# A change to a kernel

A Trainium2 kernel in Tile. Each change is traced through the code before it is run; then its result is given, and at the end why.

## The inputs

The reference program's inputs, by name, type and shape:

~~~text
x: float32 [8, 128, 36, 36]
L0_conv_c0: float32 [1, 128, 1, 1]
L0_conv_w_x: float32 [128, 128, 1, 1]
L0_conv_b_x: float32 [128]
L0_conv_w_qx: float32 [128, 128, 3, 3]
L0_conv_w_qc: float32 [128, 128, 3, 3]
L0_conv_w_kx: float32 [128, 128, 3, 3]
L0_conv_w_kc: float32 [128, 128, 3, 3]
L0_conv_w_vx: float32 [128, 128, 3, 3]
L0_conv_w_vc: float32 [128, 128, 3, 3]
L0_conv_w_z: float32 [128, 256, 1, 1]
L0_conv_b_z: float32 [128]
L0_conv_w_n: float32 [128, 256, 1, 1]
L0_conv_b_n: float32 [128]
L0_conv_w_h: float32 [128, 384, 1, 1]
L0_conv_b_h: float32 [128]
L0_conv_w_o: float32 [128, 128, 1, 1]
L0_conv_b_o: float32 [128]
L1_attn_mask: bool [4, 512]
L1_attn_Wq: float32 [128, 128]
L1_attn_bq: float32 [128]
L1_attn_Wk: float32 [128, 128]
L1_attn_bk: float32 [128]
L1_attn_w: float32 [128]
L1_attn_bw: float32 [1]
L1_ffn_gate_w: float32 [64, 128]
L1_ffn_gate_b: float32 [64]
L1_ffn_weight1: float32 [64, 129, 512]
L1_ffn_weight2: float32 [64, 513, 128]
~~~

## The kernel

This version passes the check below. Parts that the changes do not touch are left out, as marked.

~~~python
from collections import deque
from contextlib import ExitStack
import concourse.bass as bass
import concourse.tile as tile
from concourse import mybir
from concourse.masks import make_identity
from concourse._compat import with_exitstack
F32 = mybir.dt.float32
AF = mybir.ActivationFunctionType
ALU = mybir.AluOpType
AX = mybir.AxisListType
NB, C, H, W = 8, 128, 36, 36
N = H * W
HV, WV = H - 2, W - 2
HW = W // 2
D = HV * WV
CH = 432
NCH = N // CH
RC = H // NCH
T = 108
NT = N // T
TPC = CH // T
KT = [(j, min(128, N - j)) for j in range(0, N, 128)]
NKT = len(KT)
REM = KT[-1][1]
DT = 116
DTILES = [(o, min(DT, D - o)) for o in range(0, D, DT)]
NDT = len(DTILES)
KROWS = [(0, 12), (12, 11), (23, 11)]
G = 32
E, HID, O = 64, 512, 128
NHC = HID // 128
EG = 4
NGR = E // EG
NF = 8
FIVES = 4 * 5 * (NF // 2)
SLOTS = []
for m in range(NF // 2):
    for i in range(2):
        half = (m + i) % 2
        SLOTS.append((m, [slice(64 * half + 32 * h, 64 * half + 32 * h + 32) for h in range(2)]))
    SLOTS.append((NF // 2 + m, [slice(64 * h, 64 * h + 64) for h in range(2)]))
NP = len(SLOTS)
IN_TURN = [m + i for m in range(NF // 2) for i in (0, NF // 2)]
LAG = 3
SHIFT = 6.5
DVE_PAIRS = (1, 4, 7, 10)
MORE_PAIRS = (3, 9)
TURNS = (2, 5, 8, 11)
NEXT_AT = {k: IN_TURN[i : i + 2] for k, i in zip(TURNS, (1, 3, 5, 7))}
PACE = 400
HALVES = [slice(0, 64), slice(64, 128)]
REM_BANKS = [[(q + i, rows) for i in range(2) for rows in HALVES] for q in (0, 2)]
REM_BANKS.append([(NF // 2 + i, slice(0, 128)) for i in range(4)])
REM_SLOTS = [REM_BANKS[:2], REM_BANKS[2:]]
@with_exitstack
# ... lines 57 to 84 left out
):
    nc = tc.nc
    mm = nc.tensor.matmul
    ctx.enter_context(tc.manual_schedule())
    const = ctx.enter_context(tc.tile_pool(name="const", bufs=1))
    small = ctx.enter_context(tc.tile_pool(name="small", bufs=3))
    dram = ctx.enter_context(
        tc.tile_pool(name="dram", bufs=1, space=bass.MemoryType.DRAM)
    )
    def loaded(ap, name, pool=const, tag=None):
        t = pool.tile(list(ap.shape), F32, tag=tag or name, name=name)
        nc.sync.dma_start(t, ap)
        return t
    kd = [dram.tile([NKT, 128, NF * 128], F32, tag=f"kd{b % 2}", name=f"kd{b}") for b in range(NB)]
    tokd = [dram.tile([N, C], F32, tag=f"tokd{b % 2}", name=f"tokd{b}") for b in range(NB)]
    t2d = [dram.tile([C, N], F32, tag=f"t2d{b}", name=f"t2d{b}") for b in range(NB)]
    gd = [dram.tile([E, N], F32, tag=f"gd{b}", name=f"gd{b}") for b in range(NB)]
    pooled_s = const.tile([128, E * NB + 32 - NB], F32, tag="pooled", name="pooled")
    nc.gpsimd.memset(pooled_s[:, E * NB :], 0.0)
    pooled = pooled_s[:, : E * NB].rearrange("p (e b) -> p e b", b=NB)
    ident = const.tile([128, 128], F32, tag="ident", name="ident")
    make_identity(nc, ident)
    with ExitStack() as loop, ExitStack() as score:
        def pool(name, bufs, stack=loop, side="left", space=bass.MemoryType.SB):
            return stack.enter_context(
                tc.tile_pool(name=name, bufs=bufs, side=side, space=space)
            )
        big = pool("big", 8, ctx)
        etp = pool("etp", NKT + 1, ctx)
        one = pool("one", 1, ctx)
        chunks = pool("chunks", 8)
        two = pool("two", 2)
        kfp = pool("kfp", 3, score, "right")
        kstp = pool("kstp", 3, score, "right")
        qfp = pool("qfp", NF + 1, score, "right")
        lp = pool("lp", 2, score, "right")
        rpp = pool("rpp", 3, score, "right")
        acc = pool("acc", 2, score, "right")
        ps_d = pool("ps_d", 2, score, "right", bass.MemoryType.PSUM)
        ps_n = pool("ps_n", 4, space=bass.MemoryType.PSUM)
        def big_tile(name):
            return big.tile([128, NT * 128], F32, tag="big", name=name)
        def chunk_tile(name):
            return chunks.tile([128, CH], F32, tag="chunk", name=name)
        def aux(name):
            return ps_n.tile([128, 512], F32, tag="n", name=name)
        xs = {}
        def load_x(b):
            xs[b] = big_tile(f"x{b}")
            nc.sync.dma_start(xs[b][:, :N], x[b])
        raw_taps, turned_taps = {}, {}
        def load_raw_taps(w, name):
            h = big_tile(name)[:, : 12 * C].rearrange("p (y j c) -> p y j c", y=3, j=4)
            g = w.rearrange("i (y x) o -> i y x o", x=3)
            g1 = chunk_tile("g1")[:, : 3 * C].rearrange("p (y c) -> p y c", y=3)
            nc.sync.dma_start(h[:, :, 0, :], g[:, :, 0, :])
            nc.sync.dma_start(h[:, :, 3, :], g[:, :, 2, :])
            nc.sync.dma_start(g1, g[:, :, 1, :])
            raw_taps[name] = (h, g1)
# ... lines 144 to 146 left out
        load_raw_taps(w_k, "wk_t")
        w_in = [loaded(w, "w_in", chunks, "chunk") for w in (wq1, wk1)]
        load_raw_taps(w_v, "wv_t")
        load_raw_taps(w_q, "wq_t")
# ... lines 151 to 158 left out
        bw_s = const.tile([128, 1], F32, tag="bw", name="bw_s")
        nc.sync.dma_start(bw_s, bw.to_broadcast([128, 1]))
        gw_s = loaded(gate_w, "gate_w")
        gb_s = loaded(gate_b, "gate_b")
        eps = const.tile([128, 1], F32, tag="eps", name="eps")
        nc.gpsimd.memset(eps, 1e-5)
        ones = const.tile([128, 128], F32, tag="ones", name="ones")
        nc.gpsimd.memset(ones, 1.0)
        gavg = const.tile([C, C], F32, tag="gavg", name="gavg")
        gavg3 = gavg.rearrange("p (g r) -> p g r", r=C // G)
# ... lines 169 to 177 left out
        pairs = const.tile([128, 2, 2], F32, tag="pairs", name="pairs")
# ... lines 179 to 183 left out
        by_key = const.tile([128, 2, REM], F32, tag="by_key", name="by_key")
        for s in range(2):
            nc.vector.tensor_reduce(
                by_key[:, s, :], ident.rearrange("p (b m) -> p m b", m=REM), AX.X, ALU.add
            )
        xpad = one.tile([C, H + 2, W + 2], F32, tag="xpad", name="xpad")
        nc.gpsimd.memset(xpad, 0.0)
        xwin = one.tile([C, 4, (H + 2) * HW], F32, tag="xwin", name="xwin")
        for r in (0, H + 1):
            nc.gpsimd.memset(xwin[:, :, r * HW : (r + 1) * HW], 0.0)
        hb = const.tile([C, 1], F32, tag="hb", name="hb")
        def context():
# ... lines 196 to 202 left out
            vc = small.tile([C, 1], F32, tag="vc", name="vc")
# ... lines 204 to 209 left out
        LNEXP = "natural_log_exp_and_others"
        nc.scalar.preload_act_table_set(LNEXP)
        def rsqrt(dst, var):
            nc.scalar.activation(dst, var, AF.Ln, bias=eps[: var.shape[0]])
            nc.scalar.activation(dst, dst, AF.Exp, scale=-0.5)
        TAKE = (False, 0)
        def step(rest=1):
            return (False, rest)
        def matmuls(rest=0):
            return (True, rest)
        behind = [0]
        def bmm(out, lhsT, rhs, **kw):
            behind[0] += max(out.free_size(), 128) + 20
            mm(out, lhsT, rhs, **kw)
        def turned_to(out, in_, identity):
            behind[0] += 148
            nc.tensor.transpose(out, in_, identity)
# ... lines 227 to 249 left out
        def turn_taps(name, eng):
            h, g1 = raw_taps[name]
            half = chunk_tile("half")[:, : 3 * C].rearrange("p (y c) -> p y c", y=3)
            eng.tensor_add(half, h[:, :, 0, :], h[:, :, 3, :])
            eng.tensor_scalar(half, half, 0.5, None, ALU.mult)
            eng.tensor_scalar(g1, g1, 0.5, None, ALU.mult)
            eng.tensor_add(h[:, :, 1, :], half, g1)
            eng.tensor_sub(h[:, :, 2, :], half, g1)
            turned_taps[name] = dram.tile([C, 12 * C], F32, tag=name, name=f"{name}_d")
            nc.sync.dma_start(turned_taps[name], h.rearrange("p y j c -> p (y j c)"))
        def load_taps(name):
            if name in raw_taps:
                return raw_taps.pop(name)[0]
            t = big_tile(name)[:, : 12 * C]
            nc.sync.dma_start(t, turned_taps[name])
            return t.rearrange("p (y j c) -> p y j c", y=3, j=4)
        taps = {}
        def normal(b):
# ... lines 268 to 273 left out
            st = small.tile([C, NCH, 6], F32, tag="gn_st", name="gn_st")
# ... lines 275 to 277 left out
            mv = small.tile([C, 2], F32, tag="gn_mv", name="gn_mv")
# ... lines 279 to 283 left out
            gm = small.tile([C, 1], F32, tag="gm", name="gm")
            nc.vector.tensor_copy(gm, pm[:, :1])
            dev = small.tile([C, 1], F32, tag="dev", name="dev")
# ... lines 287 to 294 left out
            rs = small.tile([C, 1], F32, tag="gn_rs", name="gn_rs")
# ... lines 296 to 305 left out
            bxn = small.tile([C, 1], F32, tag="bxn", name="bxn")
# ... lines 307 to 327 left out
        def grid(t, width):
            return t.rearrange("p (a b) -> p a b", b=width)
        def conv_keys(b):
            k = convolved["k"] = big_tile("k0")
            if b == 0:
                taps["k"] = load_taps("wk_t")
            for r0, nr in KROWS:
                yield from conv_turns(
                    taps["k"], (r0, nr), 1, grid(k[:, r0 * WV : (r0 + nr) * WV], WV), True
                )
        def tanh_parts(h):
            def exp():
                nc.scalar.activation(h, h, AF.Exp, scale=2.0)
            def log():
                nc.scalar.activation(h, h, AF.Ln, bias=ones[:, 0:1])
            def share():
                nc.scalar.activation(h, h, AF.Exp, scale=-1.0)
                nc.gpsimd.tensor_scalar(h, h, -2.0, 1.0, ALU.mult, ALU.add)
            return exp, log, share
# ... lines 347 to 390 left out
                def total(j):
                    n = DTILES[j][1]
                    of = ex[0] if j == 1 else tot
                    nc.gpsimd.tensor_add(tot[:n], of[:n], ex[j][:n])
# ... lines 395 to 458 left out
        def signs():
            sign = big_tile("sign")[:, : NF * 128]
            nc.gpsimd.memset(sign, 0.0)
            for n, first, half in ((5, 0, sign[:, : NF * 64]), (6, FIVES, sign[:, NF * 64 :])):
                groups = NF * 64 >> n
                for r in range(n):
                    v = half.rearrange("p (g h b l) -> p g h b l", g=groups, b=2, l=2**r)
                    for bit, value in ((0, -1.0), (1, 1.0)):
                        w = v[:, :, :, bit, :]
# ... lines 468 to 472 left out
            return sign
        feat = {}
        def features(sign):
            for name, wt_s in zip(("a_q", "a_k"), w_in):
                tp = aux("w_t")
                nc.tensor.transpose(tp[:, :C], wt_s, ident)
                yield
                wT = chunk_tile("wT")[:, :C]
                nc.vector.tensor_copy(wT, tp[:, :C])
                yield
                a = const.tile([C, NF * 128], F32, tag=name, name=name)
                for o in range(0, NF * 128, 512):
                    pa = aux("pa")
                    mm(pa, wT, sign[:, o : o + 512], start=True, stop=True)
                    yield
                    nc.vector.tensor_copy(a[:, o : o + 512], pa)
                feat[name] = a
            wb = small.tile([128, 2], F32, tag="wb", name="wb")
            nc.vector.tensor_copy(wb[:, 0:1], w1_s)
            nc.vector.tensor_add(wb[:, 1:2], bq_s, bk_s)
            yield
            pcs = aux("pcs")
            for q in range(NF):
                mm(pcs[:, 2 * q : 2 * q + 2], sign[:, q * 128 : (q + 1) * 128], wb,
                   start=True, stop=True)
            yield
            cs_s = const.tile([128, NF], F32, tag="cs", name="cs_s")
            fb_s = const.tile([128, NF], F32, tag="fb", name="fb_s")
            pcs2 = pcs[:, : 2 * NF].rearrange("p (q t) -> p q t", t=2)
            nc.vector.tensor_copy(cs_s, pcs2[:, :, 0])
            nc.vector.tensor_scalar(fb_s, pcs2[:, :, 1], -SHIFT, None, ALU.add)
            absw = small.tile([128, 1], F32, tag="absw", name="absw")
            nc.vector.tensor_scalar(absw, w1_s, -1.0, None, ALU.mult)
            nc.vector.tensor_tensor(absw, absw, w1_s, ALU.max)
            yield
            psw = aux("psw")
            mm(psw[:, :1], ones, absw, start=True, stop=True)
            yield
            eb_s = const.tile([128, 1], F32, tag="eb", name="eb_s")
            nc.vector.tensor_sub(eb_s, bw_s, psw[:, :1])
            feat.update(cs_s=cs_s, fb_s=fb_s, eb_s=eb_s)
        prepared, made = {}, set()
        def tokens(b):
            r = xs.pop(b)
            tok = big_tile("tok")[:, : NKT * C].rearrange("p (t c) -> p t c", c=C)
            st = small.tile([128, NKT, 6], F32, tag="ln_st", name="ln_st")
            mv = small.tile([128, NKT, 2], F32, tag="ln_mv", name="ln_mv")
            nc.gpsimd.memset(mv, 1.0)
            yield matmuls(2)
            for g in range(0, NKT, 4):
                tp = aux("tpl")
                some = list(range(g, min(g + 4, NKT)))
                for t in some:
                    o, n = KT[t]
                    turned_to(
                        tp[:n, (t - g) * C : (t - g + 1) * C], r[:, o : o + n], ident
                    )
                yield TAKE
                full = sum(KT[t][1] == 128 for t in some)
                nc.vector.tensor_copy(
                    tok[:, g : g + full, :],
                    tp[:, : full * C].rearrange("p (t c) -> p t c", c=C),
                )
                for t in some[full:]:
                    n = KT[t][1]
                    nc.vector.tensor_copy(tok[:n, t, :], tp[:n, (t - g) * C : (t - g + 1) * C])
                yield matmuls()
            full = N // 128
# ... lines 541 to 545 left out
            for t, (o, n) in enumerate(KT):
                nc.vector.bn_stats(st[:n, t, :], tok[:n, t, :])
                nc.vector.bn_aggr(mv[:n, t, :], st[:n, t, :])
                if t % 2 == 1:
                    yield step()
            yield step(1)
            rs = small.tile([128, NKT], F32, tag="ln_rs", name="ln_rs")
            rsqrt(rs, mv[:, :, 1])
            xh = big_tile("xh")[:, : NKT * (C + 1)].rearrange("p (t c) -> p t c", c=C + 1)
            nc.gpsimd.memset(xh[:, :, C : C + 1], 1.0)
            yield matmuls(1)
            for g in range(0, NKT, 2):
                tp = aux("tpn")
                some = list(range(g, min(g + 2, NKT)))
                for t in some:
                    o, n = KT[t]
                    turned_to(tp[:n, (t - g) * C : (t - g + 1) * C], r[:, o : o + n], ident)
                yield TAKE
                behind[0] += 250 * len(some)
                for t in some:
                    n = KT[t][1]
                    nc.vector.tensor_scalar(
                        xh[:n, t, :C], tp[:n, (t - g) * C : (t - g + 1) * C],
                        mv[:n, t, 0:1], rs[:n, t : t + 1], ALU.subtract, ALU.mult,
                    )
                yield matmuls()
            xT = big_tile("xT")[:, :N]
            yield matmuls(2)
            for g in range(0, NKT, 4):
                tp = aux("tpc")
                some = list(range(g, min(g + 4, NKT)))
                for t in some:
                    o, n = KT[t]
                    turned_to(
                        tp[:, (t - g) * 128 : (t - g) * 128 + n], xh[:n, t, :C], ident[:n, :n]
                    )
                yield TAKE
                lo, hi = KT[g][0], KT[some[-1]][0] + KT[some[-1]][1]
                nc.vector.tensor_copy(xT[:, lo:hi], tp[:, : hi - lo])
                yield matmuls()
            xr = two.tile([128, C + 1], F32, tag="xr", name="xr")
            for i in range(TPC):
                nc.sync.dma_start(xr[32 * i : 32 * i + REM], xh[:REM, NKT - 1, :])
            prepared[b] = (xh, xT, xr)
        def first_tokens(c, hp):
            r = xs[0][:, :N]
            if c == 0:
                xh = big_tile("xh")[:, : NKT * (C + 1)].rearrange("p (t c) -> p t c", c=C + 1)
                nc.gpsimd.memset(xh[:, :, C : C + 1], 1.0)
                xr = two.tile([128, C + 1], F32, tag="xr", name="xr")
                prepared[0] = (xh, big_tile("xT")[:, :N], xr)
            xh, xT, xr = prepared[0]
            cols = slice(c * CH, (c + 1) * CH)
            for part in tanh_parts(hp[:, cols]):
                yield step(1)
                part()
            yield matmuls(2)
            po = aux("po0")
            bmm(po[:, :CH], wo_s, hp[:, cols], start=True, stop=True)
            yield TAKE
            nc.vector.scalar_tensor_tensor(
                r[:, cols], po[:, :CH], bo_s, r[:, cols], ALU.add, ALU.add
            )
            yield matmuls(1)
            for some in ([(0, 1, 2)], [(3, 4, 5)], [(6, 7, 8), (9, 10)])[c]:
                tp = aux("tpl")
                for i, t in enumerate(some):
                    o, n = KT[t]
                    turned_to(tp[:n, i * C : (i + 1) * C], r[:, o : o + n], ident)
                yield TAKE
                tok = chunk_tile("tok")[:, : 3 * C].rearrange("p (t c) -> p t c", c=C)
                st = small.tile([128, 3, 6], F32, tag="ln_st", name="ln_st")
                mv = small.tile([128, 3, 2], F32, tag="ln_mv", name="ln_mv")
                full = sum(KT[t][1] == 128 for t in some)
                if full < len(some):
                    nc.vector.memset(mv, 1.0)
                nc.vector.tensor_copy(
                    tok[:, :full, :], tp[:, : full * C].rearrange("p (t c) -> p t c", c=C)
# ... lines 624 to 633 left out
                for i, t in enumerate(some):
                    n = KT[t][1]
                    nc.vector.bn_stats(st[:n, i, :], tok[:n, i, :])
                    nc.vector.bn_aggr(mv[:n, i, :], st[:n, i, :])
                yield step(1)
                rs = small.tile([128, 3], F32, tag="ln_rs", name="ln_rs")[:, : len(some)]
                rsqrt(rs, mv[:, : len(some), 1])
                yield step(1)
                for i, t in enumerate(some):
                    n = KT[t][1]
                    nc.vector.tensor_scalar(
                        xh[:n, t, :C], tok[:n, i, :], mv[:n, i, 0:1], rs[:n, i : i + 1],
                        ALU.subtract, ALU.mult,
                    )
                yield matmuls(1)
# ... lines 649 to 660 left out
        def keys(b, tiles):
            xT = prepared[b][1]
            yield matmuls(1)
            for t in tiles:
                o, n = KT[t]
                first = (b, t) == (0, order[0])
                if first:
                    kf_of[0] = kfp.tile([128, NF, 128], F32, tag="kf", name="kf")
                for q0 in (0, NF // 2):
# ... lines 670 to 677 left out
                    else:
                        ks = kstp.tile([128, NF // 2, 128], F32, tag="ks", name="ks")
# ... lines 680 to 693 left out
        def query_block(b, c, q, qf):
            xT = prepared[b][1]
            pq = aux("pq1")
            bmm(pq[:, :CH], feat["a_q"][:, q * 128 : (q + 1) * 128], xT[:, c * CH : (c + 1) * CH],
               start=True, stop=True)
            yield TAKE
            nc.scalar.activation(qf[:, 0, :], pq[:, :CH], AF.Exp, bias=feat["fb_s"][:, q : q + 1])
            nc.gpsimd.tensor_scalar(
                qf[:, 1, :], qf[:, 0, :], feat["cs_s"][:, q : q + 1], None, ALU.mult
            )
            yield matmuls()
        attended = {}
        early = {}
        def attend_early(b, c, es):
            xh, _, xr = prepared[b]
            held = [chunk_tile("sums") for _ in range(TPC // 2)]
            for i in range(TPC):
                at = (i % 2) * (C + 1)
                sums = early[i] = held[i // 2][:T, at : at + C + 1]
                for some in (order[:5], order[6 : NKT - 2] + order[5:6]):
# ... lines 714 to 716 left out
                    if some[0] == order[0]:
                        nc.vector.tensor_copy(sums, pa)
                    else:
                        nc.vector.tensor_add(sums, pa, sums)
                    yield matmuls()
        def weigh(pa, i, some, es, xh, xr):
            for j in some:
                if j < NKT - 1:
                    e, v = es[j][:, i * T : (i + 1) * T], xh[:, j, :]
                else:
                    rows = slice(32 * i, 32 * i + REM)
                    e, v = es[j][rows, :T], xr[rows]
                bmm(pa, e, v, start=(j == some[0]), stop=(j == some[-1]))
        def attend(b, c, es):
            xh, _, xr = prepared[b]
            if c == 0:
                t2 = big_tile("t2").rearrange("p (t c) -> p t c", c=128)
                mv = two.tile([T, NT, 2], F32, tag="t2_mv", name="t2_mv")
                attended[b] = (t2, mv)
            t2, mv = attended[b]
            own = range(c * TPC, (c + 1) * TPC)
            for at in own:
                nc.sync.dma_start(t2[:T, at, :], tokd[b][at * T : (at + 1) * T])
            for i, at in enumerate(own):
                if i in early:
                    parts, sums = (order[NKT - 2 :],), early[i]
                else:
                    parts = (range(6), range(6, NKT))
                    sums = two.tile([T, C + 1], F32, tag="sums", name="sums")
# ... lines 746 to 753 left out
                inv = small.tile([T, 1], F32, tag="inv", name="inv")
                nc.vector.reciprocal(inv, pa[:, C : C + 1])
                nc.vector.scalar_tensor_tensor(
                    t2[:T, at, :], pa[:, :C], inv, t2[:T, at, :], ALU.mult, ALU.add
                )
                st = small.tile([T, 6], F32, tag="t2_st", name="t2_st")
                nc.vector.bn_stats(st, t2[:T, at, :])
                nc.vector.bn_aggr(mv[:, at, :], st)
                yield matmuls()
            if c == NCH - 1:
                prepared.pop(b)
            if b == NB - 1:
                yield from gate_logits(b, [c])
        def gating(b):
            yield from gate_logits(b, range(NCH))
            yield from gate_tokens(b)
        logits = {}
        def gate_logits(b, chunks):
            t2, mv = attended[b]
            if b not in logits:
                logits[b] = (
                    big_tile("probs")[:E, :N],
                    small.tile([E, NCH], F32, tag="mx", name="mx"),
                )
            pr, mx = logits[b]
            tiles = range(chunks[0] * TPC, (chunks[-1] + 1) * TPC)
            yield step(2)
            rs = small.tile([T, len(tiles)], F32, tag="t2_rs", name="t2_rs")
            rsqrt(rs, mv[:, tiles[0] : tiles[-1] + 1, 1])
            yield matmuls()
            def turned(c, name):
                tp = aux("tp2")
                for j in range(TPC):
                    turned_to(tp[:, j * T : (j + 1) * T], t2[:T, c * TPC + j, :], ident[:T, :T])
                return tp, chunk_tile(name)
            for c in chunks:
                tp, tt = turned(c, "t2T")
                yield TAKE
                nc.vector.tensor_copy(tt, tp[:, :CH])
                nc.sync.dma_start(t2d[b][:, c * CH : (c + 1) * CH], tt)
                yield matmuls(1)
                for j0 in range(0, TPC, 2):
                    tp = aux("tp3")
                    for j in (j0, j0 + 1):
                        turned_to(tp[:T, j * C : (j + 1) * C], tt[:, j * T : (j + 1) * T], ident)
                    yield TAKE
                    behind[0] += 500
                    for j in (j0, j0 + 1):
                        t = c * TPC + j
                        nc.vector.tensor_scalar(
                            t2[:T, t, :], tp[:T, j * C : (j + 1) * C],
                            mv[:, t, 0:1], rs[:, t - tiles[0] : t - tiles[0] + 1],
                            ALU.subtract, ALU.mult,
                        )
                    yield matmuls()
            for c in chunks:
                tp, xc = turned(c, "xc")
                yield TAKE
                nc.vector.tensor_copy(xc, tp[:, :CH])
                yield matmuls(2)
                pg = aux("pg")
                bmm(pg[:E, :CH], gw_s, xc, start=True, stop=True)
                yield TAKE
                nc.vector.tensor_scalar(
                    pr[:, c * CH : (c + 1) * CH], pg[:E, :CH], gb_s, None, ALU.add, ALU.max,
                    accum_out=mx[:, c : c + 1],
                )
                yield matmuls()
        def gate_tokens(b):
            t2, _ = attended.pop(b)
            pr, mx = logits.pop(b)
            nm = small.tile([E, 1], F32, tag="nm", name="nm")
            yield step()
            nc.vector.tensor_reduce(nm, mx, AX.X, ALU.max, negate=True)
            yield step(2)
            top = small.tile([E, 8], F32, tag="top", name="top")
            inv = small.tile([E, 1], F32, tag="ginv", name="ginv")
            tot = small.tile([E, NCH], F32, tag="tot", name="tot")
            gt = big_tile("gt")[:E, :N]
            if b == NB - 1:
                nc.scalar.activation(pr, pr, AF.Exp, bias=nm, accum_out=tot[:, 0:1])
                nc.vector.reciprocal(inv, tot[:, 0:1])
                nc.scalar.activation(pr, pr, AF.Copy, scale=inv)
                nc.vector.max(out=top, in_=pr)
                nc.vector.match_replace(out=gt, in_to_replace=top, in_values=pr, imm_value=0.0)
                nc.vector.tensor_sub(gt, pr, gt)
            else:
                parts = [slice(c * CH, (c + 1) * CH) for c in range(NCH)]
                tops = gt[:, : NCH * 8].rearrange("p (c k) -> p c k", k=8)
                for c, cols in enumerate(parts):
                    nc.scalar.activation(
                        pr[:, cols], pr[:, cols], AF.Exp, bias=nm, accum_out=tot[:, c : c + 1]
                    )
                    yield step()
                yield step()
                nc.vector.tensor_reduce(inv, tot, AX.X, ALU.add)
                nc.vector.reciprocal(inv, inv)
                for cols in parts:
                    yield step()
                    nc.gpsimd.tensor_scalar(pr[:, cols], pr[:, cols], inv, None, ALU.mult)
                for c, cols in enumerate(parts):
                    yield step()
                    nc.vector.max(out=tops[:, c, :], in_=pr[:, cols])
                nc.vector.max(out=top, in_=gt[:, : NCH * 8])
                yield step()
                nc.vector.match_replace(out=gt, in_to_replace=top, in_values=pr, imm_value=0.0)
                for cols in parts:
                    yield step()
                    nc.gpsimd.tensor_sub(gt[:, cols], pr[:, cols], gt[:, cols])
            nc.sync.dma_start(gd[b], gt)
            yield matmuls(3)
            half = NT // 2
            gT = []
            for g in range(2):
                tp = aux("tpg")
                for j in range(half):
                    t = g * half + j
                    turned_to(
                        tp[:T, j * E : (j + 1) * E], gt[:, t * T : (t + 1) * T], ident[:E, :E]
                    )
                yield TAKE
                gT.append(chunk_tile("gT")[:T, : half * E].rearrange("p (t e) -> p t e", e=E))
                nc.vector.tensor_copy(
                    gT[g], tp[:T, : half * E].rearrange("p (t e) -> p t e", e=E)
                )
                yield matmuls(g)
            pp = aux("ppool")
            for t in range(NT):
                bmm(pp[:, :E], t2[:T, t, :], gT[t // half][:, t % half, :],
                    start=(t == 0), stop=(t == NT - 1))
            yield TAKE
            nc.vector.tensor_copy(pooled[:, :, b], pp[:, :E])
            yield matmuls()
        res = []
        w1s, w2s, ffn_bias = {}, {}, []
        def first_weights():
            t = one.tile(list(xwin.shape), F32, tag="xwin", name="w0").rearrange(
                "p j n -> p (j n)"
            )
            w1s[0] = t[:, : EG * HID].rearrange("p (e h) -> p e h", e=EG)
            nc.sync.dma_start(w1s[0], weight1[:EG, :128, :].rearrange("e d h -> d e h"))
            b1_s = t[:E, EG * HID : (EG + 1) * HID]
            nc.sync.dma_start(b1_s, weight1[:, 128, :])
            b2_s = t[:, (EG + 1) * HID : (EG + 1) * HID + O]
            for h in range(2):
                nc.sync.dma_start(b2_s[E * h : E * (h + 1)], weight2[:, HID, :])
            ffn_bias.extend((b1_s, b2_s))
        def residuals(n):
            for b in range(n):
                res.append(big_tile("res")[:, :N])
                nc.sync.dma_start(res[b], t2d[b])
                yield step()
        def drain(*gens):
            for g in gens:
                for _ in g:
                    pass
        order = list(range(NKT - 1))
        order.insert(5, NKT - 1)
        units = [(b, c, j) for b in range(NB) for c in range(NCH) for j in order]
        slots = []
        for u, (b, c, j) in enumerate(units):
            slots += [(u, k) for k in range(len(REM_SLOTS) if j == NKT - 1 else NP)]
        kf_of, qf_of, lq_of, live = {}, {}, {}, {}
        def banks(u, k):
            return 2 if units[u][2] < NKT - 1 else len(REM_SLOTS[k])
        group_of, ends = [], set()
        for p, (u, k) in enumerate(slots):
            rem = units[u][2] == NKT - 1
            alone = not rem and k % 3 == 0
            first = alone or (k == 0 if rem else k % 3 == 1)
            group_of.append((p, 0) if first else (group_of[-1][0], banks(u, k - 1)))
            if alone or not first:
                ends.add(p)
        def prefetch(u):
            if u < len(units) and u not in kf_of:
                b, c, j = units[u]
                assert (b, j) in made
                n = 128 if j < NKT - 1 else 32
                kf = kfp.tile([128, NF, 128], F32, tag="kf", name="kf")
                nc.sync.dma_start(
                    kf[:, :, :n], kd[b][j].rearrange("p (q t) -> p q t", t=128)[:, :, :n]
                )
                kf_of[u] = kf
        def new_block(b, c, q):
            qf = qfp.tile([128, 2, CH], F32, tag="qf", name="qf")
            qf_of[b, c, q] = qf
            return query_block(b, c, q, qf)
# ... lines 941 to 953 left out
        def denominators(p):
# ... lines 955 to 957 left out
            d = ps_d.tile([128, 2, 512], F32, tag="d", name="d")
# ... lines 959 to 961 left out
            if g == p:
                alone = p in ends
                lq_of[g] = lp.tile(
# ... lines 965 to 971 left out
        def numerators(p):
            ns = [ps_n.tile([128, 512], F32, tag="n", name="n") for _ in range(banks(*slots[p]))]
            products(*slots[p], 1, ns)
            return [ps[:, :CH] for ps in ns]
        def ends_chunk(u):
            return units[u][2] == order[-1]
        def ending(u):
            return nc.vector if u == len(units) - 1 else nc.gpsimd
        def terms(p, ns):
# ... lines 981 to 985 left out
            if not rem and (k in DVE_PAIRS or k in MORE_PAIRS and ends_chunk(u)):
                if k == DVE_PAIRS[0]:
                    live["d"] = acc.tile([128, CH], F32, tag="accd", name="accd")
# ... lines 989 to 996 left out
            else:
                rp = rpp.tile([128, 2, CH], F32, tag="rp", name="rp")
# ... lines 999 to 1004 left out
                elif k == 2:
                    live["p"] = acc.tile([128, 2, CH], F32, tag="accp", name="accp")
# ... lines 1007 to 1011 left out
        def sums(u):
            s = live.pop("p")
            ending(u).tensor_add(s[:, 0, :], s[:, 0, :], s[:, 1, :])
            d = live.pop("d")
            ending(u).tensor_add(d, s[:, 0, :], d)
            return d
        es = {}
        def exps(p, u, d):
            b, c, j = units[u]
            while urgent and (b, c) != (0, 0) and len(es.get((b, c), ())) == 1:
                urgent.run(p)
            e = etp.tile([128, CH], F32, tag="e", name="e")
            nc.scalar.activation(e[:, : d.shape[-1]], d, AF.Exp, bias=feat["eb_s"])
            es.setdefault((b, c), {})[j] = e
            if (b, c) == (NB - 1, NCH - 1) and len(es[b, c]) == NKT - 2:
                urgent.append(attend_early(b, c, es[b, c]))
            if len(es[b, c]) == NKT:
                urgent.append(attend(b, c, es.pop((b, c))))
        def rem_scores(p, u, rps):
            yield matmuls()
            ps = aux("rem")
            for h, rp in enumerate(rps):
                for i in range(TPC):
                    mm(ps[32 * i : 32 * i + 32, :T], by_key.rearrange("p x m -> p (x m)"),
                       rp[:, i * T : (i + 1) * T], start=(h == 0), stop=(h == len(rps) - 1))
            behind[0] += 3 * (T + 20)
            yield TAKE
            exps(p + 2, u, ps[:, :T])
            yield matmuls()
        class Lane(deque):
            wants_matmuls, ready = True, 0
            def run(self, p):
                says = next(self[0], None)
                if says is None:
                    self.popleft()
                self.wants_matmuls, rest = says or (True, 0)
                self.ready = p + rest
            def due(self, p, wants_matmuls):
                return self and self.wants_matmuls == wants_matmuls and self.ready <= p
        first_of_all, urgent, gates, background = lanes = [Lane() for _ in range(4)]
        balance = [0]
        def take_turns(p, k):
            for lane in lanes:
                if lane.due(p, False) and (k not in DVE_PAIRS or lane is first_of_all):
                    lane.run(p)
        def matmul_turn(p, turn, among):
            balance[0] = min(balance[0] + PACE, 3 * PACE)
            while turn:
                for lane in among:
                    paced = balance[0] < 0
                    if lane is not first_of_all and paced or lane is gates and urgent:
                        continue
                    if lane.due(p, True):
                        break
                else:
                    return
                before = behind[0]
                lane.run(p)
                while lane.due(p, False):
                    lane.run(p)
                balance[0] -= behind[0] - before
        drain(normal(0))
        for name in ("wv_t", "wq_t"):
# ... lines 1075 to 1078 left out
        def first_chunk_done(c, hp):
            if c == NCH - 1:
                urgent.append(first_tokens(c, hp))
                return
            aside.append(first_tokens(c, hp))
            if c == 1:
                aside.append(keys(0, order[:1]))
                aside.extend(new_block(0, 0, q) for q in IN_TURN[:4])
        rest = 0
        for i, _ in enumerate(layer0(0)):
            if rest > 0 or i <= 24 or not aside:
                rest -= 1
                continue
            says = next(aside[0], 0)
            if says == 0:
                aside.popleft()
            elif says is not None:
                rest = 2 * says[1]
        left = list(aside)
# ... lines 1098 to 1106 left out
        urgent.appendleft(keys(0, order[3:5]))
        urgent.append(keys(0, order[5:]))
        pending = deque()
        for p, (u, k) in enumerate(slots):
            b, c, j = units[u]
            rem = j == NKT - 1
            if k == 0:
                prefetch(u + 2)
                if c == 0 and j == 1:
                    if b > 0:
                        gates.append(gating(b - 1))
                    if b == NB - 1:
                        gates.append(residuals(4))
                        first_weights()
                    if b + 1 < NB:
                        background.extend(
                            (normal(b + 1), conv_keys(b + 1), layer0(b + 1), tokens(b + 1),
# ... lines 1124 to 1128 left out
            terms(p, ns)
            if pending and pending[0][0] <= p:
                exps(p, *pending.popleft()[1:])
            last = p + 1 == len(slots) or slots[p + 1][0] != u
            if j == order[-1] and u + 1 < len(units):
                for q in NEXT_AT.get(k, ()):
                    first_of_all.append(new_block(*units[u + 1][:2], q))
            elif j == order[-2] and last and u + 2 < len(units):
                first_of_all.append(new_block(*units[u + 2][:2], IN_TURN[0]))
            behind_rem = k == 0 and u > 0 and units[u - 1][2] == NKT - 1
            matmul_turn(
                p, k == 1 if rem else k in TURNS or behind_rem,
                lanes[:1] if behind_rem else lanes,
            )
            if last and rem:
                first_of_all.append(rem_scores(p, u, live.pop("rem")))
            elif last:
                pending.append((p + 7, u, sums(u)))
        while pending:
            exps(p, *pending.popleft()[1:])
        take_turns(len(slots), 0)
        assert not first_of_all and not gates and not background
        score.close()
        wts = ctx.enter_context(
            tc.tile_pool(name="wts", bufs=10, side="right", reuse_waits="tile")
        )
        hidp = ctx.enter_context(tc.tile_pool(name="hidp", bufs=2, side="right"))
        ps_last = ctx.enter_context(
            tc.tile_pool(name="ps_last", bufs=4, side="right", space=bass.MemoryType.PSUM)
        )
        to_load = deque()
        for g in range(1, NGR + 2):
            if g < NGR:
                to_load.append((w1s, g))
            if g >= 2:
                to_load.append((w2s, g - 2))
        def load_next():
            of, g = to_load.popleft()
            es = slice(g * EG, (g + 1) * EG)
            of[g] = wts.tile([128, EG, HID], F32, tag="w", name="w")
            if of is w1s:
                nc.sync.dma_start(of[g], weight1[es, :128, :].rearrange("e d h -> d e h"))
            else:
                nc.sync.dma_start(
                    of[g], weight2[es, :HID, :].rearrange("e (p c) o -> p e (c o)", c=NHC)
                )
        urgent.run(len(slots))
        for _ in range(10):
            load_next()
        b1_s, b2_s = ffn_bias
        drain(*urgent)
        gates = [[etp.tile([128, CH], F32, tag="e", name="gates") for _ in range(NCH)]
                 for _ in range(NB // 2)]
        def load_gates(b):
            half = slice(E * (b % 2), E * (b % 2) + E)
            for c in range(NCH):
                nc.sync.dma_start(gates[b // 2][c][half], gd[b][:, c * CH : (c + 1) * CH])
        for b in range(NB - 1):
            load_gates(b)
        res.append(big_tile("res")[:, :N])
        nc.sync.dma_start(res[4], t2d[4])
        drain(gate_tokens(NB - 1))
    last = ctx.enter_context(tc.tile_pool(name="last", bufs=1))
    ends_p = ctx.enter_context(tc.tile_pool(name="ends", bufs=2))
    ps_more = ctx.enter_context(
        tc.tile_pool(name="ps_more", bufs=4, space=bass.MemoryType.PSUM)
    )
    def aux(name, of=ps_last):
        return of.tile([128, 512], F32, tag="aux", name=name)
    for b in range(len(res), NB):
        res.append(big_tile("res")[:, :N])
        nc.sync.dma_start(res[b], t2d[b])
    load_gates(NB - 1)
    by_image = last.tile([O, NB, E], F32, tag="by_image", name="by_image")
    hidden, hidden_t, outs = {}, {}, deque()
    def inner(g):
        ph = aux("phid")
        of_group = ident[:E, g * EG : (g + 1) * EG].rearrange("p (q x) -> p q x", x=1)
        which = hidp.tile([E, EG * 32], F32, tag="which", name="which")
        nc.gpsimd.tensor_copy(
            which.rearrange("p (q x) -> p q x", q=EG), of_group.to_broadcast([E, EG, 32])
        )
        mm(ph, which, b1_s, start=True, stop=False)
        for q in range(EG):
            o = (g * EG + q) * NB
            mm(ph[32 * q : 32 * q + 32, :], pooled_s[:, o : o + 32], w1s[g][:, q, :],
               start=False, stop=True)
        x = hidp.tile([128, HID], F32, tag="hid", name="hid")
        nc.scalar.activation(x, ph, AF.Gelu)
        hidden[g] = x
    def turned(g):
        x = hidden.pop(g)
        pt = aux("phT", ps_more)
        for c in range(NHC):
            nc.tensor.transpose(pt[:, c * 128 : (c + 1) * 128], x[:, c::NHC], ident)
        xt = hidp.tile([128, NHC, 128], F32, tag="hidT", name="hidT")
        nc.vector.tensor_copy(xt.rearrange("p c b -> p (c b)"), pt)
        hidden_t[g] = xt
    def outer(g):
        xt = hidden_t.pop(g)
        po = aux("pout")[:, :O]
        for c in range(NHC):
            for q in range(EG):
                mm(po[32 * q : 32 * q + 32, :], xt[:, c, 32 * q : 32 * q + 32],
                   w2s[g][:, q, c * O : (c + 1) * O],
                   start=(c == 0), stop=(c == NHC - 1))
        of_group = ends_p.tile([128, O], F32, tag="outs", name="outs")
        nc.vector.tensor_copy(of_group, po)
        outs.append((g, of_group))
    def sort_outs():
        g, of_group = outs.popleft()
        pt = aux("poT", ps_more)[:, :128]
        nc.tensor.transpose(pt, of_group, ident)
        nc.vector.tensor_copy(
            by_image[:, :, g * EG : (g + 1) * EG].rearrange("o b q -> o q b"),
            pt.rearrange("o (q x) -> o q x", q=EG)[:, :, :NB],
        )
    for g in range(NGR + 2):
# ... lines 1247 to 1250 left out
        if 0 <= g - 1 < NGR:
            turned(g - 1)
        if len(outs) > 1 or g == NGR + 1:
            sort_outs()
        for _ in range(min(1 + (g >= 2), len(to_load))):
# ... lines 1256 to 1259 left out
    for h in range(NB // 2):
# ... lines 1261 to 1264 left out
        eos.append(last.tile([128, O], F32, tag=f"eo{h}", name="eo"))
        nc.vector.tensor_add(eos[h], pt, b2_s)
    for h in range(NB // 2):
        for c in range(NCH):
# ... lines 1269 to 1273 left out
            for i in range(2):
                r = res[2 * h + i][:, cols]
                if i == 1 and c < NCH - 1:
                    held = ends_p.tile([128, CH], F32, tag="held", name="held")
# ... lines 1278 to 1283 left out
def kernel(**inputs):
# ... lines 1285 to 1290 left out
    def taps(w):
        return w.transpose(1, 2, 3, 0).reshape(C, 9, C)
    def column(v):
        return v.reshape(-1, 1)
# ... lines 1295 to 1325 left out
    for name, v in laid.items():
        v = _np.ascontiguousarray(v)
        arrays[f"in_{name}_dram"] = v
        args.append(
            nc.dram_tensor(
# ... lines 1331 to 1333 left out
    args.append(nc.dram_tensor("out_0_dram", (NB, C, N), F32, kind="ExternalOutput").ap())
# ... lines 1335 to 1339 left out
~~~

## The check

Each version is built for the chip and then run in the instruction-level simulator with its race detector on. The run must end, and the outputs must be finite and agree with the reference within bounds. A version can fail by a data race, a semaphore race, a deadlock, NaN or inf, wrong values, a read of memory that it has not written, or a refusal by the build. The simulator fills memory that was never written with NaN and refuses most reads of bytes that still belong to an earlier tile. Tile gives a tile its slot at its first write; tiles of one tag take their slots in the order in which the code first writes them, while other ready work may be reordered; a deadlock over slots is found when the kernel is built.

## Change 1, to the kernel above

~~~diff
--- before.py
+++ after.py
@@ -114,12 +114,12 @@
         one = pool("one", 1, ctx)
         chunks = pool("chunks", 8)
         two = pool("two", 2)
+        acc = pool("acc", 2, score, "right")
+        rpp = pool("rpp", 3, score, "right")
+        lp = pool("lp", 2, score, "right")
+        qfp = pool("qfp", NF + 1, score, "right")
         kfp = pool("kfp", 3, score, "right")
         kstp = pool("kstp", 3, score, "right")
-        qfp = pool("qfp", NF + 1, score, "right")
-        lp = pool("lp", 2, score, "right")
-        rpp = pool("rpp", 3, score, "right")
-        acc = pool("acc", 2, score, "right")
         ps_d = pool("ps_d", 2, score, "right", bass.MemoryType.PSUM)
         ps_n = pool("ps_n", 4, space=bass.MemoryType.PSUM)
         def big_tile(name):
@@ -528,6 +528,7 @@
                         tp[:n, (t - g) * C : (t - g + 1) * C], r[:, o : o + n], ident
                     )
                 yield TAKE
+                behind[0] += 400
                 full = sum(KT[t][1] == 128 for t in some)
                 nc.vector.tensor_copy(
                     tok[:, g : g + full, :],
@@ -580,6 +581,7 @@
                         tp[:, (t - g) * 128 : (t - g) * 128 + n], xh[:n, t, :C], ident[:n, :n]
                     )
                 yield TAKE
+                behind[0] += 400
                 lo, hi = KT[g][0], KT[some[-1]][0] + KT[some[-1]][1]
                 nc.vector.tensor_copy(xT[:, lo:hi], tp[:, : hi - lo])
                 yield matmuls()
@@ -772,7 +774,7 @@
             t2, mv = attended[b]
             if b not in logits:
                 logits[b] = (
-                    big_tile("probs")[:E, :N],
+                    big_tile("probs")[:E],
                     small.tile([E, NCH], F32, tag="mx", name="mx"),
                 )
             pr, mx = logits[b]
@@ -786,13 +788,20 @@
                 for j in range(TPC):
                     turned_to(tp[:, j * T : (j + 1) * T], t2[:T, c * TPC + j, :], ident[:T, :T])
                 return tp, chunk_tile(name)
+            at_end = b == NB - 1 and chunks[-1] == NCH - 1
             for c in chunks:
                 tp, tt = turned(c, "t2T")
                 yield TAKE
+                if at_end:
+                    for t in tiles:
+                        nc.vector.tensor_scalar(
+                            t2[:T, t, :], t2[:T, t, :], mv[:, t, 0:1],
+                            rs[:, t - tiles[0] : t - tiles[0] + 1], ALU.subtract, ALU.mult,
+                        )
                 nc.vector.tensor_copy(tt, tp[:, :CH])
                 nc.sync.dma_start(t2d[b][:, c * CH : (c + 1) * CH], tt)
                 yield matmuls(1)
-                for j0 in range(0, TPC, 2):
+                for j0 in () if at_end else range(0, TPC, 2):
                     tp = aux("tp3")
                     for j in (j0, j0 + 1):
                         turned_to(tp[:T, j * C : (j + 1) * C], tt[:, j * T : (j + 1) * T], ident)
@@ -818,25 +827,42 @@
                     pr[:, c * CH : (c + 1) * CH], pg[:E, :CH], gb_s, None, ALU.add, ALU.max,
                     accum_out=mx[:, c : c + 1],
                 )
+                if b == NB - 1:
+                    nc.vector.max(
+                        out=pr[:, N + 8 * c : N + 8 * c + 8], in_=pr[:, c * CH : (c + 1) * CH]
+                    )
                 yield matmuls()
+        def keep_awake(n):
+            ps = aux("idle")
+            for i in range(n):
+                mm(ps, ones, feat["a_k"][:, :512], start=True, stop=True)
         def gate_tokens(b):
             t2, _ = attended.pop(b)
-            pr, mx = logits.pop(b)
+            scores, mx = logits.pop(b)
+            pr = scores[:, :N]
             nm = small.tile([E, 1], F32, tag="nm", name="nm")
             yield step()
             nc.vector.tensor_reduce(nm, mx, AX.X, ALU.max, negate=True)
             yield step(2)
             top = small.tile([E, 8], F32, tag="top", name="top")
             inv = small.tile([E, 1], F32, tag="ginv", name="ginv")
+            if b == NB - 1:
+                each = chunk_tile("each")[:E, :E]
             tot = small.tile([E, NCH], F32, tag="tot", name="tot")
             gt = big_tile("gt")[:E, :N]
             if b == NB - 1:
-                nc.scalar.activation(pr, pr, AF.Exp, bias=nm, accum_out=tot[:, 0:1])
+                keep_awake(6)
+                nc.vector.max(out=top, in_=scores[:, N : N + 8 * NCH])
+                nc.vector.match_replace(out=gt, in_to_replace=top, in_values=pr, imm_value=-1e30)
+                all_of = big_tile("all")[:E, :N]
+                nc.scalar.activation(all_of, pr, AF.Exp, bias=nm, accum_out=tot[:, 0:1])
                 nc.vector.reciprocal(inv, tot[:, 0:1])
-                nc.scalar.activation(pr, pr, AF.Copy, scale=inv)
-                nc.vector.max(out=top, in_=pr)
-                nc.vector.match_replace(out=gt, in_to_replace=top, in_values=pr, imm_value=0.0)
-                nc.vector.tensor_sub(gt, pr, gt)
+                nc.vector.tensor_scalar(each, ident[:E, :E], inv, None, ALU.mult)
+                for g in range(2):
+                    cols = slice(g * N // 2, (g + 1) * N // 2)
+                    nc.scalar.activation(gt[:, cols], gt[:, cols], AF.Exp, bias=nm)
+                    nc.vector.tensor_sub(gt[:, cols], all_of[:, cols], gt[:, cols])
+                nc.scalar.activation(all_of, gt, AF.Copy, scale=inv)
             else:
                 parts = [slice(c * CH, (c + 1) * CH) for c in range(NCH)]
                 tops = gt[:, : NCH * 8].rearrange("p (c k) -> p c k", k=8)
@@ -860,10 +886,15 @@
                 for cols in parts:
                     yield step()
                     nc.gpsimd.tensor_sub(gt[:, cols], pr[:, cols], gt[:, cols])
-            nc.sync.dma_start(gd[b], gt)
+            nc.sync.dma_start(gd[b], all_of if b == NB - 1 else gt)
             yield matmuls(3)
             half = NT // 2
             gT = []
+            if b == NB - 1:
+                ps = aux("each")
+                mm(ps[:T, :E], ones[:E, :T], each, start=True, stop=True)
+                shares = chunk_tile("shares")[:T, :E].rearrange("p (x e) -> p x e", x=1)
+                nc.vector.tensor_copy(shares[:, 0, :], ps[:T, :E])
             for g in range(2):
                 tp = aux("tpg")
                 for j in range(half):
@@ -873,9 +904,11 @@
                     )
                 yield TAKE
                 gT.append(chunk_tile("gT")[:T, : half * E].rearrange("p (t e) -> p t e", e=E))
-                nc.vector.tensor_copy(
-                    gT[g], tp[:T, : half * E].rearrange("p (t e) -> p t e", e=E)
-                )
+                turned_gt = tp[:T, : half * E].rearrange("p (t e) -> p t e", e=E)
+                if b == NB - 1:
+                    nc.vector.tensor_mul(gT[g], turned_gt, shares.to_broadcast([T, half, E]))
+                else:
+                    nc.vector.tensor_copy(gT[g], turned_gt)
                 yield matmuls(g)
             pp = aux("ppool")
             for t in range(NT):
@@ -1137,7 +1170,7 @@
                 first_of_all.append(new_block(*units[u + 2][:2], IN_TURN[0]))
             behind_rem = k == 0 and u > 0 and units[u - 1][2] == NKT - 1
             matmul_turn(
-                p, k == 1 if rem else k in TURNS or behind_rem,
+                p, not rem and (k in TURNS or behind_rem),
                 lanes[:1] if behind_rem else lanes,
             )
             if last and rem:
@@ -1172,6 +1205,7 @@
                 nc.sync.dma_start(
                     of[g], weight2[es, :HID, :].rearrange("e (p c) o -> p e (c o)", c=NHC)
                 )
+        keep_awake(4)
         urgent.run(len(slots))
         for _ in range(10):
             load_next()
~~~

### Trace

1. Hunks in order.
   - Pools: the right-side SBUF pools `acc`, `rpp`, `lp`, `qfp`, `kfp`, `kstp` are opened in another order, with the same bufs.
   - `tokens`: `behind[0] += 400` twice, a Python counter.
   - `gate_logits`: `probs` keeps all columns of its `big` tile. With `at_end`, t2 tiles are normalised in place and the `tp3` loop is skipped. For the last image `max` writes 8 values per chunk at `N + 8 * c`.
   - `keep_awake`: matmuls into an `n` bank.
   - `gate_tokens`, last image: a `chunk` tile `each`, a new `big` tile `all`, exps on logits, a halved subtract and a scaled copy.
   - The store to `gd` takes `all_of`. Bank `each`, chunk tile `shares`, and a `tensor_mul` into `gT`.
   - `matmul_turn`: no turn in remainder units.
   - `keep_awake(4)` after `score.close()`.

2. Pools. The six pools keep their sizes and stay on the right in `score`, so the total is unchanged. `wts` opens after `score.close()` with `reuse_waits="tile"` and now overlies other neighbours. Its loads wait for accessors of the tiles beneath. Tile records those accesses, and `pending` is emptied before the close.

3. Width of `probs`. `big_tile` is `[128, NT * 128]`, 1536 columns. The writes start at 1296, 1304 and 1312 and end at 1320. `gate_logits` for image 7 is called with `[c]` for c = 0, 1, 2, so all 24 columns are written before `scores[:, N : N + 8 * NCH]` is read. `gate_tokens` sets `pr = scores[:, :N]`, so its other reads keep their shape.

4. `at_end`. It holds only for b = 7, chunks = [2]; `tiles` is 8..11 and `rs` has columns 0..3. The transposes read raw t2 first, then VectorE overwrites t2 in place. Can the overwrite pass the transposes? They access the same tile, and Tile tracks that WAR. `tt` comes from PSUM `tp`, so `t2d` still gets raw values. The second `turned(c, "xc")` reads normalised t2, as before. The removed `tp3` path only turned the same data back, so no needed value goes with it.

5. Arithmetic for the last image. `match_replace` puts -1e30 over the top 8 logits. Exp with bias `nm` gives 0 there and the ordinary exp elsewhere. `all_of - gt` leaves the eight exps, and elsewhere equal inputs through one function cancel. The halves are columns 0..647 and 648..1295. Does -1e30 give NaN? It is finite and Exp of it is 0. `each` is the identity with row e scaled by inv[e]; `ones[:E, :T]` transposed times it gives inv[e] in column e on all 108 partitions. Multiplying the turned [108, 6, 64] values by that equals scaling before the transpose. The multiply has one PSUM input, which VectorE allows, and writes SBUF.

6. PSUM. `aux("idle")` is one 512-column fp32 bank, all matmuls with start and stop true. Matmuls complete in program order, as the Trainium skill says under TensorE, so overwrites of one another are ordered. `ones` and `feat["a_k"]` were written long before. `ps_n` has four slots; `idle` frees once its matmuls end, and `each` once `shares` is copied. The old `aux` is still bound, since the redefinition follows the with block.

7. Chunk slots. In `gate_tokens(7)`, `each`, `shares`, `gT[0]` and `gT[1]` are live: 4 of 8. The two held `sums` tiles end with `attend`, which `drain(*urgent)` completes earlier.

8. Big slots. `big = pool("big", 8, ctx)` has one tag, `big`, hence 8 slots. Does `big_tile("all")` find one? Live tiles when `drain(gate_tokens(NB - 1))` runs:
   - `residuals(4)` was queued in `gates`, and `assert not first_of_all and not gates and not background` shows it ended: res 0, 1, 2, 3. That is 4 slots.
   - Right before the drain: `res.append(big_tile("res")[:, :N])` and `nc.sync.dma_start(res[4], t2d[4])`. That is 5.
   - `t2` of image 7, read later by `bmm(pp[:, :E], t2[:T, t, :], ...)`. That is 6.
   - `probs`, written by `gate_logits` and read through `pr`. That is 7.
   - `gt`, first written by `match_replace`. That is 8.
   - `all`, first written by the Exp that follows. That is 9.
   The former code had exactly 8, because it exponentiated `pr` in place.

9. Can one of the eight be released before the first write of `all`? The res tiles are read at the end through `r = res[2 * h + i][:, cols]` for h = 0..3, i = 0, 1, covering indices 0 to 4. Those reads follow the gated values of every image and the expert outputs, which need `pooled[:, :, 7]`, produced by this `gate_tokens`. `t2` is needed for that same pooling. `gt` is read by `nc.scalar.activation(gt[:, cols], gt[:, cols], ...)` and by the subtract, both after `all_of` in the code, and the subtract also reads `all_of`. `probs` has its last read in `nc.scalar.activation(all_of, pr, AF.Exp, ...)`, the very instruction that needs the slot, so its release depends on that instruction. `xh` and `xT` of image 7 end with `attend`, which is why res 4 and `gt` fit, and those two slots are already counted as reused.

10. Could the tally be too high? Each entry is a separate `big_tile` call with a later access in printed lines. Left-out lines could only add holders or readers. Tiles of one tag are first written in code order, so `res[4]` has its slot before `gt` and `all`. The cycle is closed: the first write of `all` waits for a release, and every possible release waits, directly or through the pooling, for that write.

11. `matmul_turn`. Remainder units lose their turn at k = 1, while `balance` still grows up to its cap. `rem_scores` is served by the `behind_rem` turn at k = 0 of the next unit. Whether every key tile is `made` before `prefetch` depends partly on left-out lines of `keys`; nothing printed shows a miss.

12. Weighing. The arithmetic, PSUM use and chunk slots hold. The ninth live `big` tile on eight slots is met on every schedule, while the kernel is being built. The forecast is a deadlock over slots at `big_tile("all")`.

Verdict before the run: it deadlocks (chance of passing: 4 in 100).

### Result

The version deadlocked.

~~~text
DeadlockException: Deadlock detected!
Tile which_52598 (needed by I-52599, InstTensorCopy from kernel.py::1242) is waiting for a slot of tag 'which' (without tag= or offset=, a tile's tag is its name) of pool 'hidp' (bufs=2); all of that tag's slots are held by which_52567, which_52579.
Tile all_52498 (needed by I-52499, InstActivation from kernel.py::858) is waiting for a slot of tag 'big' of pool 'big' (bufs=8); all of that tag's slots are held by gt_52488, probs_49002, res_48074, res_48076, res_48105, res_48120, res_52480, t2_48702.
If the tiles on a line above must be live at the same time, raise bufs= for their tag or give some of them another tag.
  line 1369, in kernel: with _tile.TileContext(nc) as tc:
~~~

## Trying a fix

Steps 8 and 9 found it: `all_52498` needs a ninth `big` slot, and `res_52480` is the early `res[4]`. The wait on `which` follows from that stall. Loading `res[4]` after `gate_tokens` leaves eight; the existing `range(len(res), NB)` loop does so.

~~~diff
--- before.py
+++ after.py
@@ -1220,6 +1220,4 @@
         for b in range(NB - 1):
             load_gates(b)
-        res.append(big_tile("res")[:, :N])
-        nc.sync.dma_start(res[4], t2d[4])
         drain(gate_tokens(NB - 1))
     last = ctx.enter_context(tc.tile_pool(name="last", bufs=1))
~~~

Four residuals, `t2`, `probs`, `gt` and `all` take exactly eight slots. Residuals 4 to 7 are then first written as those last four end, with the pooling and the `gd` store, none of which needs a later residual. No pool grows. The risk is a fault that the deadlock hid, in the new arithmetic or in reused PSUM and pool space; the trace's account of these holds on the printed lines. Chance of passing: 87 in 100.

The patched version passed the check.

The run confirms the count of eight and that the wait on `which` came from the same stall, since nothing in `hidp` was changed; it was a run of the check, not on a chip. The patch cures the fault and gives up the load of `res[4]` ahead of the last gate. Another place is the Exp: after `match_replace` it could overwrite `pr`, whose old values nobody reads again. That other place was not tried. All hunks of the change passed together in that run; none was run alone. In the forecast, only `t2` ends with the pooling and only `all` with the `gd` store: `probs` ends with the Exp into `all`, and `gt` with its transposes and the scaled copy.

## Why change 1 failed

The deciding rule is Tile's: a tile gets its slot at its first write, and that write waits while all slots of its tag are held. A wait for a slot that only instructions needing the new tile can free never ends, and the build finds it. Before the change the last image's Exp wrote `pr` in place, so no further tile of the tag was needed.

On a chip. The build stops while the instructions are being ordered, so no program exists and nothing reaches a chip.

The trace in hindsight. Steps 8 and 9 decided it. Step 7 is false in "are live: 4 of 8": `each` is last read by `mm(ps[:T, :E], ones[:E, :T], each, ...)`, before `shares` is first written from `ps`, so at most 3 of its four named tiles must be live together. The conclusion that chunk slots suffice is unaffected. Step 9 is also wrong that `xT` of image 7 ends with `attend`: `attend` takes only `xh` and `xr` from `prepared[b]`, and the printed readers of `xT` are in `keys` and `query_block`; its slot is free by then all the same, so the tally stands. Step 11 rested partly on left-out lines of `keys`; the pass of the patched version, which keeps that `matmul_turn` edit, settles it for the check. The same pass settles the doubts on `at_end` and the -1e30 replacement.

To carry over. When a change adds a tile to a tag, as when an in-place operation is made to write a new tile, count all tiles of that tag live at its first write, prefetched ones included. If they and the new tile outnumber the slots, check whether some holder's last use can come before that write.
